# A change to a kernel

A Trainium2 kernel in Tile. Each change is traced through the code before it is run; then its result is given, and at the end why.

## The inputs

The reference program's inputs, by name, type and shape:

~~~text
x: float32 [16, 256, 256]
ctx_1024: float32 [16, 120, 256]
g_xattn: float32 [1]
g_ffn: float32 [1]
L0_xattn_pe: float32 [512, 64]
L0_xattn_W_in: float32 [256, 256]
L0_xattn_b_in: float32 [256]
L0_xattn_g_ln: float32 [256]
L0_xattn_beta_ln: float32 [256]
L0_xattn_Wp1: float32 [64, 320]
L0_xattn_bp1: float32 [320]
L0_xattn_Wp2: float32 [320, 256]
L0_xattn_bp2: float32 [256]
L0_xattn_a: float32 [1]
L0_xattn_g1: float32 [256]
L0_xattn_be1: float32 [256]
L0_xattn_W1a: float32 [256, 512]
L0_xattn_b1a: float32 [512]
L0_xattn_W1b: float32 [512, 256]
L0_xattn_b1b: float32 [256]
L0_xattn_g2: float32 [256]
L0_xattn_be2: float32 [256]
L0_xattn_W2a: float32 [256, 512]
L0_xattn_b2a: float32 [512]
L0_xattn_W2b: float32 [512, 256]
L0_xattn_b2b: float32 [256]
L0_ffn_Wm: float32 [256, 256]
L0_ffn_bm: float32 [256]
L0_ffn_expert_emb: float32 [32, 16]
L0_ffn_W1: float32 [16, 32, 128]
L0_ffn_b1: float32 [16, 128]
L0_ffn_W2: float32 [16, 128, 32]
L0_ffn_b2: float32 [16, 32]
L0_ffn_Wo: float32 [256, 256]
L0_ffn_bo: float32 [256]
~~~

## The kernel

This version passes the check below.

~~~python
from contextlib import ExitStack
from functools import partial
from itertools import chain
import concourse.bass as bass
import concourse.tile as tile
from concourse import mybir
from concourse.masks import make_identity
from concourse._compat import with_exitstack
FP = mybir.dt.float32
FR = mybir.dt.float32r
I32 = mybir.dt.int32
AF = mybir.ActivationFunctionType
ALU = mybir.AluOpType
AX = mybir.AxisListType
PSUM = bass.MemoryType.PSUM
DRAM = bass.MemoryType.DRAM
P = 128
B, L, D = 16, 256, 256
S = 120
SH = S // 2
LF = 512
DPOS = 64
DP1 = DPOS + D
DFF = 2 * D
NM = DFF // P
H, HD, E, I = 8, 32, 16, 128
NT = B * L // P
NB = 8
TB = 512
EPS = 1e-5
PW = 320
CH = 8
NK = D // CH
KST = 3 * HD + 2
GE = 2
AHEAD = 3
LOG2E = 1.4426950408889634
MAGIC = 1.5 * 2**23 + 127
EXP2 = (-0.00132646, 0.00967162, -0.05550735, 0.2402224, -0.69314698)
NH = 4
N1 = 4
BY_SCALAR = 8, 0, 0
FINISH = 8 * 3 * D
ROUTE = 8 * P + 12 * TB + 7 * TB + 4 * P
MLP = 8 * P + 24 * TB + 12 * NM * D
IDLE = 2 * TB
PARTS = 1, 1, 1
HALVES = ("turn", "first", "turn", "first"), ("conv", "second", "conv", "second")
SHARES = ("gpsimd", 0, 3), ("vector", 3, 2), ("vector", 5, 3)
AT = 5, 7
RATE = 2
LATE = 0
SPARSE = 2
LAG = 2
LOAD = E + 2
LASTS = 20, 20
SWITCH = 20, 16
COLS, at = {}, 0
for name, n in (
    ("bp1", 3), ("bp2", 2), ("g1", 2), ("be1", 2), ("b1a", 4), ("g2", 2), ("be2", 2), ("b2a", 4),
    ("bm", 2), ("b2", 16), ("a", 1), ("g_xattn", 1), ("g_ffn", 1),
):
    COLS[name] = at
    at += n
NCOL = at
ROWS_Z = {n: i * D for i, n in enumerate(("b_in", "g_ln", "beta_ln"))}
ROWS = {n: i * D for i, n in enumerate(("b1b", "b2b", "bo"))}
NROW = 3 * D
@with_exitstack
def block_kernel(
    ctx: ExitStack, tc, x, ctx_t, pe_t, cols, rows_z, rows, W_in, Wp1, Wp2, W1a, W1b, W2a, W2b,
    Wm, emb, W1, b1, W2, Wo, out,
):
    nc = tc.nc
    dram = ctx.enter_context(tc.tile_pool(name="dram", bufs=1, space=DRAM))
    base = ctx.enter_context(tc.tile_pool(name="base", bufs=1))
    const = ctx.enter_context(tc.tile_pool(name="const", bufs=1))
    small = ctx.enter_context(tc.tile_pool(name="small", bufs=2))
    x_tiles = x.rearrange("(t p) d -> p t d", p=P)
    out_tiles = out.rearrange("(t p) d -> p t d", p=P)
    cv = const.tile([P, NCOL], FP, name="cv")
    ident = const.tile([P, P], FP, name="ident")
    rev = const.tile([P, E], FP, name="rev")
    Y = const.tile([P, NT, D], FP, name="Y")
    mv1 = const.tile([P, NT, 2], FP, name="mv1")
    mv2 = const.tile([P, NT, 2], FP, name="mv2")
    mv3 = const.tile([P, NT, 2], FP, name="mv3")
    def col(name, i=0, n=P):
        c = COLS[name] + i
        return cv[0:n, c : c + 1]
    def scalar(name, func):
        t = const.tile([P, 1], FP, name=f"s_{name}")
        nc.scalar.activation(t, col(name), func)
        return t
    def split(hi, lo, src, scale, eng=None):
        eng = eng or nc.vector
        eng.tensor_scalar(hi, src, scale, None, ALU.mult)
        nc.vector.scalar_tensor_tensor(lo, src, scale, hi.bitcast(FP), ALU.mult, ALU.subtract)
    def rsqrt_eps(name, v, n, parts=P, twice=False, pool=small):
        m = 2 * n if twice else n
        ve, r, t = (
            pool.tile([P, m], FP, name=f"{name}_{k}", tag=f"{name}_{k}", bufs=2)[0:parts]
            for k in ("ve", "r", "t")
        )
        nc.vector.tensor_scalar(ve[:, 0:n], v, EPS, None, ALU.add)
        if twice:
            nc.vector.tensor_scalar(ve[:, n:], v, 1 + EPS, EPS * EPS, ALU.mult, ALU.add)
        nc.vector.tensor_scalar(
            t.bitcast(I32), ve.bitcast(I32), 1, None, ALU.arith_shift_right
        )
        nc.vector.tensor_scalar(
            r.bitcast(I32), t.bitcast(I32), -1.0, float(0x5F3759DF), ALU.mult, ALU.add
        )
        for _ in range(3):
            nc.vector.scalar_tensor_tensor(t, r, -0.5, r, ALU.mult, ALU.mult)
            nc.vector.tensor_tensor(t, t, ve, ALU.mult)
            nc.vector.scalar_tensor_tensor(r, t, 1.5, r, ALU.add, ALU.mult)
        return r
    def stats(mv, i, src, parts=P):
        st = small.tile([P, 6], FP, name="bn", tag="bn", bufs=4)[0:parts]
        nc.vector.bn_stats(st, src)
        nc.vector.bn_aggr(mv[0:parts, i, :], st)
    def normed(dst, src, mv, t0, r, by_scalar):
        mean = mv[:, t0 : t0 + 4, 0]
        if by_scalar:
            off = small.tile([P, 4], FP, name="off", tag="off", bufs=4)
            nc.vector.scalar_tensor_tensor(off, mean, -1.0, r, ALU.mult, ALU.mult)
        for j in range(4):
            c = slice(j, j + 1)
            if by_scalar:
                nc.scalar.activation(
                    dst[:, j, :], src[:, j, :], AF.Identity, bias=off[:, c], scale=r[:, c]
                )
            else:
                nc.vector.tensor_scalar(
                    dst[:, j, :], src[:, j, :], mean[:, c], r[:, c], ALU.subtract, ALU.mult
                )
    def parted(dst, src, row, n):
        for j in range(0, 4, 4 // n):
            k = slice(j, j + 4 // n)
            nc.gpsimd.tensor_tensor(
                dst[:, k, :], src[:, k, :], row.unsqueeze(1).to_broadcast([P, 4 // n, D]), ALU.add
            )
    def three(out, pairs):
        n = len(pairs)
        for i, ((l_hi, l_lo), (r_hi, r_lo)) in enumerate(pairs):
            for j, (l, r) in enumerate(((l_hi, r_hi), (l_hi, r_lo), (l_lo, r_hi))):
                nc.tensor.matmul(
                    out=out, lhsT=l, rhs=r, start=(i == 0 and j == 0),
                    stop=(i == n - 1 and j == 2),
                )
    def shift_through(ps, w, be, b, dst):
        for m in range(NM):
            for k in range(2):
                nc.tensor.matmul(
                    out=ps[:, m : m + 1], lhsT=w[:, k, bass.ts(m, P)], rhs=col(be, k),
                    start=(k == 0), stop=(k == 1),
                )
            yield
        c = COLS[b]
        nc.vector.tensor_tensor(dst, ps[:, 0:NM], cv[:, c : c + NM], ALU.add)
    def pair(pool, name, shape, bufs=1):
        return tuple(
            pool.tile(shape, FR, name=f"{name}_{k}", tag=f"{name}_{k}", bufs=bufs)
            for k in ("hi", "lo")
        )
    places = [None]
    def turn(job, bank):
        places.append(places.pop(0))
        job.nt = places[0] or pair(base, "nt", [P, 2, TB])
        for k in range(2):
            ps = bank("turn")
            for j in range(4):
                nc.tensor.transpose(ps[:, bass.ts(j, P)], job.n[:, j, bass.ts(k, P)], ident)
            hi, lo = (t[:, k] for t in job.nt)
            nc.scalar.copy(hi, ps)
            nc.vector.tensor_tensor(lo, ps, hi.bitcast(FP), ALU.subtract)
            yield 4 * P
    def project(ps, job, w, m):
        hi, lo = job.nt
        c = bass.ts(m, P)
        three(ps, [((w[0][:, k, c], w[1][:, k, c]), (hi[:, k], lo[:, k])) for k in range(2)])
    behind = {}
    def first(job, bank, w, b, bh, by_table):
        job.s = []
        for m in range(NM):
            ps = bank("first")
            project(ps, job, w, m)
            hi, lo = pair(s_in[0], "s", [P, TB], s_in[1])
            job.s.append((hi, lo))
            f = base.tile([P, TB], FP, name="silu", tag="silu", bufs=2)
            if by_table:
                nc.scalar.activation(hi, ps, AF.Silu, bias=b[:, m : m + 1])
                behind["act"] = nc.scalar.activation(f, ps, AF.Silu, bias=b[:, m : m + 1])
            else:
                nc.scalar.activation(f, ps, AF.Tanh, bias=bh[:, m : m + 1], scale=0.5)
                nc.vector.tensor_scalar(f, f, 0.5, 0.5, ALU.mult, ALU.add)
                nc.vector.scalar_tensor_tensor(f, ps, b[:, m : m + 1], f, ALU.add, ALU.mult)
                nc.vector.tensor_copy(hi, f)
            eng = nc.vector if by_table and m >= NM // 2 else nc.gpsimd
            ins = eng.tensor_tensor(lo, f, hi.bitcast(FP), ALU.subtract)
            if eng is nc.gpsimd:
                behind["pool"] = ins
            yield 6 * TB
    def second(job, bank, v, done, wide):
        s = job.s
        def part(ps, j2, j, k, halves, whole):
            c = bass.ts(2 * j2 + j, P)
            for i, (l, r) in halves:
                nc.tensor.matmul(
                    out=ps[:, j, :], lhsT=s[k][l][:, c], rhs=v[r][:, k],
                    start=(k == 0 and i == 0 and not (whole and j)),
                    stop=(k == NM - 1 and i == 2 and not (whole and not j)),
                )
        halves = tuple(enumerate(((0, 0), (0, 1), (1, 0))))
        def two():
            return bank("second").rearrange("p (j d) -> p j d", j=2)
        if wide:
            both = [two(), two()]
            for k in range(NM):
                for h in (halves[:2], halves[2:]):
                    for j in range(4):
                        part(both[j // 2], j // 2, j % 2, k, h, True)
                if k < NM - 1:
                    yield
            for j2 in range(2):
                done(j2, both[j2])
            yield
            return
        for j2 in range(2):
            ps = two()
            for j in range(2):
                for k in range(NM):
                    part(ps, j2, j, k, halves, False)
                if j == 0:
                    yield 3 * NM * D
            done(j2, ps)
            yield 3 * NM * D
    class Mlp2:
        def __init__(self, i):
            self.i = i
        def norms(self):
            t0 = 4 * self.i
            for j in range(4):
                stats(mv2, t0 + j, Y[:, t0 + j, :])
            self.r = rsqrt_eps("r2", mv2[:, t0 : t0 + 4, 1], 4)
        def prep(self):
            t0 = 4 * self.i
            self.x = base.tile([P, 4, D], FP, name="xr", tag="xr")
            nc.sync.dma_start(self.x, x_tiles[:, t0 : t0 + 4, :])
            self.n = base.tile([P, 4, D], FP, name="n", tag="n")
            normed(self.n, Y[:, t0 : t0 + 4, :], mv2, t0, self.r, self.i < BY_SCALAR[1])
            nc.vector.scalar_tensor_tensor(
                self.x, Y[:, t0 : t0 + 4, :], tgx, self.x, ALU.mult, ALU.add
            )
            parted(self.x, self.x, tb2b, PARTS[0])
        def first(self, bank):
            return first(self, bank, w2, b2f, b2h, self.i < 2)
        def second(self, bank):
            t0 = 4 * self.i
            def done(j2, ps):
                y = Y[:, t0 + 2 * j2 : t0 + 2 * j2 + 2, :]
                nc.vector.scalar_tensor_tensor(
                    y, ps, tgx, self.x[:, 2 * j2 : 2 * j2 + 2, :], ALU.mult, ALU.add
                )
                for j in (t0 + 2 * j2, t0 + 2 * j2 + 1):
                    stats(mv3, j, Y[:, j, :])
            return second(self, bank, v2, done, self.i < 2)
    def exp(d, y, m, p):
        nc.vector.tensor_scalar(y, d, LOG2E, -126.0, ALU.mult, ALU.max)
        nc.vector.tensor_scalar(m, y, MAGIC, None, ALU.add)
        nc.vector.scalar_tensor_tensor(y, m, MAGIC, y, ALU.subtract, ALU.subtract)
        nc.vector.tensor_scalar(m.bitcast(I32), m.bitcast(I32), 23, None, ALU.logical_shift_left)
        nc.vector.tensor_scalar(p, y, EXP2[0], EXP2[1], ALU.mult, ALU.add)
        nc.vector.tensor_tensor(p, p, y, ALU.mult)
        for c in EXP2[2:]:
            nc.vector.scalar_tensor_tensor(p, p, c, y, ALU.add, ALU.mult)
        nc.vector.scalar_tensor_tensor(y, p, 1.0, m, ALU.add, ALU.mult)
    NG = 4 * H
    grp = [P, NG, E]
    g_d = {}
    class Route:
        def __init__(self, i):
            self.i = i
        def norms(self):
            t0 = 4 * self.i
            self.r = rsqrt_eps("r3", mv3[:, t0 : t0 + 4, 1], 4)
        def prep(self):
            t0 = 4 * self.i
            y = Y[:, t0 : t0 + 4, :]
            self.n = base.tile([P, 4, D], FP, name="n", tag="n")
            normed(self.n, y, mv3, t0, self.r, self.i < BY_SCALAR[2])
            parted(y, y, tbo, PARTS[2])
        def first(self, bank):
            self.t = pair(route, "t", [P, 2, TB])
            self.td = dram.tile([2, 2, HD, 4, TB], FP, name="t_d", tag="t_d", bufs=2)
            for q in range(2):
                hi, lo = (t[:, q] for t in self.t)
                ps = bank("first")
                project(ps, self, wm, q)
                nc.scalar.activation(hi, ps, AF.Identity, bias=col("bm", q))
                nc.vector.scalar_tensor_tensor(
                    lo, ps, col("bm", q), hi.bitcast(FP), ALU.add, ALU.subtract
                )
                for k, t in enumerate((hi, lo)):
                    nc.sync.dma_start(
                        self.td[q, k].rearrange("r h t -> h r t"), t.bitcast(FP)
                    )
                yield 6 * TB
        def second(self, bank):
            ps = bank("second")
            pairs = [((bd[0][:, q], bd[1][:, q]), tuple(t[:, q] for t in self.t)) for q in range(2)]
            three(ps, pairs)
            lgt = route.tile([P, TB], FP, name="gt", tag="gt")
            nc.scalar.copy(lgt, ps)
            lg = bank("turn")
            for j in range(4):
                nc.tensor.transpose(lg[:, bass.ts(j, P)], lgt[:, bass.ts(j, P)], ident)
            lg = lg.rearrange("p (j q n) -> p j q n", j=4, q=2)
            lg = lg.rearrange("p j q (g e) -> p (j q g) e", e=E)
            def t3(name):
                return route.tile(grp, FP, name=name, tag=name)
            def t2(name):
                return small.tile([P, NG], FP, name=name, tag=name)
            def wide(t):
                return t.unsqueeze(2).to_broadcast(grp)
            top = t2("top")
            nc.vector.tensor_reduce(top, lg, AX.X, ALU.max)
            d = t3("d")
            nc.vector.tensor_tensor(d, lg, wide(top), ALU.subtract)
            yield 7 * TB
            c, one = t3("c"), t3("one")
            ex = t3("ex")
            if self.i:
                exp(d, ex, c, one)
                yield
            else:
                nc.scalar.activation(ex, d, AF.Exp)
            revb = rev.unsqueeze(1).to_broadcast(grp)
            nc.vector.scalar_tensor_tensor(c, d, 0.0, revb, ALU.is_equal, ALU.mult)
            k1 = t2("k1")
            nc.vector.tensor_reduce(k1, c, AX.X, ALU.max)
            nc.vector.tensor_tensor(one, c, wide(k1), ALU.is_equal)
            yield
            nc.vector.scalar_tensor_tensor(d, one, -3e38, d, ALU.mult, ALU.add)
            nc.vector.tensor_reduce(top, d, AX.X, ALU.max)
            nc.vector.tensor_tensor(c, d, wide(top), ALU.is_equal)
            yield
            nc.vector.tensor_tensor(c, c, revb, ALU.mult)
            nc.vector.tensor_reduce(k1, c, AX.X, ALU.max)
            yield
            total = t2("total")
            nc.vector.tensor_reduce(total, ex, AX.X, ALU.add)
            rden = t2("rden")
            nc.vector.reciprocal(rden, total)
            nc.vector.tensor_tensor(d, c, wide(k1), ALU.is_equal)
            nc.gpsimd.tensor_tensor(one, one, d, ALU.add)
            nc.gpsimd.tensor_tensor(ex, ex, one, ALU.mult)
            nc.gpsimd.tensor_tensor(ex, ex, wide(rden), ALU.mult)
            self.ex = ex
            yield
            yield
        def last(self, bank):
            ex = self.ex
            ps = bank("turn")
            for j in range(4):
                nc.tensor.transpose(
                    ps[:, bass.ts(j, P)],
                    ex[:, 8 * j : 8 * j + 8, :].rearrange("p h e -> p (h e)"), ident,
                )
            gt = route.tile([P, TB], FP, name="gt", tag="gt")
            nc.vector.tensor_copy(gt, ps)
            gd = dram.tile([P, TB], FP, name="g_d", tag="g_d", bufs=2)
            nc.sync.dma_start(gd, gt)
            g_d[self.i] = gd
            yield 4 * P
    def some(gen, n=1):
        for _ in range(n):
            next(gen, None)
    def load_stacks(i, td):
        for q in range(2):
            t = stacks[(2 * i + q) % 3]
            for part, n in ((0, 2), (2 * HD, 1)):
                src = bass.AP(
                    tensor=td.tensor, offset=td.offset + 2 * q * HD * 4 * TB,
                    ap=[[4 * TB, n * HD], [1, 4 * TB]],
                )
                nc.sync.dma_start(
                    t[part : part + n * HD].rearrange("p h t -> p (h t)").bitcast(FP), src
                )
    with ExitStack() as ph:
        banks = {
            name: ph.enter_context(tc.tile_pool(name=f"b_{name}", bufs=2, space=PSUM))
            for name in ("turn", "first", "second", "conv")
        }
        def bank(name):
            return banks[name].tile([P, TB], FP, name=f"b_{name}", tag=f"b_{name}")
        early = ph.enter_context(tc.tile_pool(name="early", bufs=2, side="right"))
        s_in = early, NM + 2
        cst = ph.enter_context(ExitStack())
        conv_p = cst.enter_context(tc.tile_pool(name="conv_p", bufs=1, side="right"))
        front_st = ph.enter_context(ExitStack())
        front = front_st.enter_context(tc.tile_pool(name="front", bufs=1))
        zn = conv_p.tile([S, (D + 1) * B], FP, name="zn")
        w1 = tuple(early.tile([P, 2, DFF], FR, name=f"w1_{k}", bufs=1) for k in ("hi", "lo"))
        v1 = tuple(early.tile([P, NM, D], FR, name=f"v1_{k}", bufs=1) for k in ("hi", "lo"))
        filt_d = dram.tile([D, 2 * PW], FP, name="filt_d")
        xs, hankel = {}, {}
        bc = early.tile([P, NROW], FP, name="bc", bufs=1)
        def row(name):
            return bc[:, ROWS[name] : ROWS[name] + D]
        def load_x(i):
            xs[i] = early.tile([P, 4, D], FP, name="xb", tag="xb", bufs=3)
            queue = nc.gpsimd if 2 <= i <= N1 else nc.sync
            queue.dma_start(xs[i], x_tiles[:, 4 * i : 4 * i + 4, :])
        def hank_tile():
            return conv_p.tile([P, CH * L], FP, name="hk", tag="hk", bufs=NH)
        def load_hankel(n):
            t = hank_tile()[0:S].rearrange("p (c l) -> p c l", c=CH)
            for par in range(2):
                src = bass.AP(
                    tensor=filt_d.tensor,
                    offset=filt_d.offset + n * CH * 2 * PW + par * PW,
                    ap=[[1, SH], [2 * PW, CH], [1, L]],
                )
                nc.sync.dma_start(t[par * SH : (par + 1) * SH], src)
            hankel[n] = t
        def staged(src, k, n, queue):
            t = early.tile([P, 4 * D], FP, name="stage", tag="stage", bufs=2)
            t = t.rearrange("p (k n) -> p k n", n=n)[:, 0:k]
            queue.dma_start(t, src)
            return t
        f1, f2, *f3 = (hank_tile() for _ in range(NH))
        s1 = f1[:, 0 : 3 * LF].rearrange("p (m l) -> p m l", m=3)
        window = f1[:, 3 * LF :]
        pe_sb = f2[0:DPOS, 0:LF]
        wp1 = f2[0:DPOS, LF : LF + DP1]
        wp2 = f2[:, LF + DP1 : LF + DP1 + 3 * D].rearrange("p (m d) -> p m d", m=3)
        nc.sync.dma_start(cv, cols)
        nc.sync.dma_start(pe_sb, pe_t)
        nc.sync.dma_start(wp1, Wp1)
        nc.sync.dma_start(wp2[:, 0:2, :], Wp2[0 : 2 * P, :].rearrange("(c p) n -> p c n", p=P))
        nc.sync.dma_start(wp2[0:DPOS, 2, :], Wp2[2 * P : DP1, :])
        w_in = front.tile([P, 2, D], FP, name="w_in")
        nc.scalar.dma_start(w_in, W_in.rearrange("(c p) n -> p c n", p=P))
        ctx_r = ctx_t.rearrange("(c p) n -> p c n", p=P)
        ctx_sb = [
            t[:, 8 * S * g : 8 * S * (g + 1)].rearrange("p (c n) -> p c n", c=2)
            for t, g in ((f3[0], 0), (f3[0], 1), (f3[1], 0), (f3[1], 1))
        ]
        def load_ctx(g):
            nc.scalar.dma_start(ctx_sb[g], ctx_r[:, :, bass.ts(g, 4 * S)])
        load_ctx(0)
        bz = front.tile([P, 3 * D], FP, name="bz")
        nc.scalar.dma_start(bz, rows_z.partition_broadcast(P))
        load_x(0)
        for g in (1, 2, 3):
            load_ctx(g)
        w1a = staged(W1a.rearrange("(c p) n -> p c n", p=P), 2, DFF, nc.sync)
        nc.scalar.dma_start(bc, rows.partition_broadcast(P))
        w1b = staged(W1b.rearrange("(c p) n -> p c n", p=P), NM, D, nc.sync)
        load_x(1)
        for t, step, start in ((window, 1, 0), (rev, -1, E)):
            nc.gpsimd.iota(
                t, pattern=[[step, t.shape[1]]], base=start, channel_multiplier=0,
                allow_small_or_imprecise_dtypes=True,
            )
        make_identity(nc, ident)
        ones = front.tile([P, 8 * TB // P], FR, name="ones")
        nc.gpsimd.memset(ones.bitcast(FP), 1.0)
        nc.scalar.copy(ones, ones.bitcast(FP))
        unit = dram.tile([P, 8 * TB // P], FP, name="unit")
        nc.scalar.dma_start(unit, ones.bitcast(FP))
        pick = front.tile([2 * HD, S], FR, name="pick")
        nc.gpsimd.memset(pick.bitcast(FP), 0.0)
        for k in (0, HD):
            nc.gpsimd.memset(pick[k : k + 1].bitcast(FP), 1.0)
        nc.scalar.copy(pick, pick.bitcast(FP))
        b_in = front.tile([2 * HD, D], FR, name="b_in")
        nc.vector.tensor_copy(b_in, bz[0 : 2 * HD, 0:D])
        low = slice(HD, 2 * HD)
        nc.vector.tensor_tensor(b_in[low], bz[low, 0:D], b_in[low].bitcast(FP), ALU.subtract)
        nc.gpsimd.memset(zn[:, D * B :], 0.0)
        filt = front.tile([P, 2, 2, PW], FP, name="filt")
        nc.gpsimd.memset(filt, 0.0)
        ea = scalar("a", AF.Exp)
        tgx = scalar("g_xattn", AF.Tanh)
        tgf = scalar("g_ffn", AF.Tanh)
        nea = const.tile([P, 1], FP, name="nea")
        nc.vector.tensor_scalar(nea, ea, -1.0, None, ALU.mult)
        nc.scalar.activation(window, window, AF.Exp, scale=nea)
        for m, n in enumerate((P, P, DPOS)):
            ps = bank("second")
            nc.tensor.matmul(
                out=ps[0:n], lhsT=wp1[:, m * P : m * P + n], rhs=pe_sb, start=True, stop=True
            )
            nc.scalar.activation(s1[0:n, m, :], ps[0:n], AF.Silu, bias=col("bp1", m, n))
        for c in range(2):
            ps = bank("conv")
            for m, n in enumerate((P, P, DPOS)):
                nc.tensor.matmul(
                    out=ps, lhsT=wp2[0:n, m, bass.ts(c, P)], rhs=s1[0:n, m, :],
                    start=(m == 0), stop=(m == 2),
                )
            for par in range(2):
                nc.vector.scalar_tensor_tensor(
                    filt[:, c, par, SH - 1 + par : SH - 1 + par + LF // 2],
                    ps.rearrange("p (m r) -> p r m", r=2)[:, par, :],
                    col("bp2", c),
                    window.rearrange("p (m r) -> p r m", r=2)[:, par, :],
                    ALU.add, ALU.mult,
                )
            nc.sync.dma_start(
                filt_d[bass.ts(c, P), :], filt[:, c].rearrange("p r w -> p (r w)")
            )
        for n in range(NH):
            load_hankel(n)
        zn3 = zn[:, 0 : D * B].rearrange("s (d b) -> s b d", b=B)
        def zrow(name, n):
            o = ROWS_Z[name]
            return bz[0:S, o : o + D].unsqueeze(1).to_broadcast([S, n, D])
        class Context:
            def __init__(self, half):
                self.half = half
            def product(self):
                self.mv = front.tile([P, 8, 2], FP, name="mvz", tag="mvz", bufs=2)
                self.ps = []
                for t in range(4):
                    ps = bank(HALVES[self.half][t]).rearrange("p (j d) -> p j d", j=2)
                    self.ps.append(ps)
                    for j in range(2):
                        out = ps[0:S, j, :]
                        nc.tensor.matmul(out=out, lhsT=pick, rhs=b_in, start=True, stop=False)
                        for k in range(2):
                            nc.tensor.matmul(
                                out=out,
                                lhsT=ctx_sb[2 * self.half + t // 2][
                                    :, k, bass.ts(2 * (t % 2) + j, S)
                                ],
                                rhs=w_in[:, k, :], start=False, stop=(k == 1),
                            )
                    for j in range(2):
                        stats(self.mv, 2 * t + j, ps[0:S, j, :], S)
            def norm(self):
                mean, var = (self.mv[0:S, :, k] for k in range(2))
                rz = rsqrt_eps("rz", var, 8, S, pool=front)
                off = front.tile([P, 8], FP, name="offz", tag="offz", bufs=2)[0:S]
                nc.vector.scalar_tensor_tensor(off, mean, -1.0, rz, ALU.mult, ALU.mult)
                z = f3[self.half][0:S].rearrange("p (b d) -> p b d", d=D)
                for j in range(8):
                    c = slice(j, j + 1)
                    nc.scalar.activation(
                        z[:, j, :], self.ps[j // 2][0:S, j % 2, :], AF.Identity, bias=off[:, c],
                        scale=rz[:, c],
                    )
                for eng, j, n in SHARES:
                    eng = getattr(nc, eng)
                    part = z[:, j : j + n, :]
                    eng.tensor_tensor(part, part, zrow("g_ln", n), ALU.mult)
                    eng.tensor_tensor(
                        zn3[:, 8 * self.half + j : 8 * self.half + j + n, :], part,
                        zrow("beta_ln", n), ALU.add,
                    )
        done_k = 0
        done_b = 0
        class Mlp1:
            def __init__(self, i):
                self.i = i
            def norms(self):
                i = self.i
                if i + 1 < NB and i + 1 not in xs:
                    load_x(i + 1)
                self.x = xb = xs.pop(i)
                t0 = 4 * i
                for j in range(4):
                    stats(mv1, t0 + j, xb[:, j, :])
                var = mv1[:, t0 : t0 + 4, 1]
                self.r = rsqrt_eps("r1", var, 4, twice=True)
            def prep(self):
                i, t0, xb, both = self.i, 4 * self.i, self.x, self.r
                self.n = early.tile([P, 4, D], FP, name="n1", tag="n1")
                normed(self.n, xb, mv1, t0, both[:, 4:8], i >= BY_SCALAR[0])
                normed(xb, xb, mv1, t0, both[:, 0:4], True)
                parted(xb, xb, row("b1b"), PARTS[1])
            def first(self, bank):
                return first(self, bank, w1, b1f, None, True)
            def second(self, bank):
                def done(j2, ps):
                    nonlocal done_b
                    xb = self.x[:, 2 * j2 : 2 * j2 + 2, :]
                    t = 4 * self.i + 2 * j2
                    y = Y[:, t : t + 2, :]
                    d = done_k * CH
                    if d:
                        nc.vector.tensor_tensor(
                            xb[:, :, 0:d], ps[:, :, 0:d], xb[:, :, 0:d], ALU.add
                        )
                        nc.gpsimd.tensor_tensor(
                            y[:, :, 0:d], xb[:, :, 0:d], y[:, :, 0:d], ALU.mult
                        )
                    if d < D:
                        nc.vector.tensor_tensor(y[:, :, d:], ps[:, :, d:], xb[:, :, d:], ALU.add)
                    done_b += 1
                return second(self, bank, v1, done, True)
        y4 = Y.rearrange("p (b h) d -> p h b d", h=2)
        turned = {}
        def conv_mm(k):
            hk = hankel.pop(k)
            ps = bank("conv").rearrange("p (g l) -> p g l", g=2)
            for g in range(2):
                for c in range(4):
                    d = k * CH + 4 * g + c
                    nc.tensor.matmul(
                        out=ps[bass.ts(c, 2 * B), g, :], lhsT=zn[:, d * B : (d + 2) * B],
                        rhs=hk[:, 4 * g + c, :], start=True, stop=True,
                    )
            t = conv_p.tile([P, 2, L], FP, name="cvs", tag="cvs", bufs=2)
            nc.scalar.copy(t, ps)
            turned[k] = t
            if k + NH < NK:
                load_hankel(k + NH)
        def conv_turn(k):
            nonlocal done_k
            t = turned.pop(k)
            ps = bank("turn")
            for h in range(2):
                for g in range(2):
                    nc.tensor.transpose(
                        ps[:, bass.ts(2 * h + g, P)], t[:, g, bass.ts(h, P)], ident
                    )
            v = ps.rearrange("p (h d b) -> p h b d", h=2, d=CH)
            b = done_b
            for h in range(2):
                y = y4[:, h, :, bass.ts(k, CH)]
                if b:
                    nc.vector.tensor_tensor(y[:, 0:b], v[:, h, 0:b], y[:, 0:b], ALU.mult)
                if b < B:
                    nc.vector.tensor_copy(y[:, b:], v[:, h, b:B])
            done_k += 1
        def conv():
            for k in range(NK):
                conv_mm(k)
                if k:
                    conv_turn(k - 1)
                yield
            conv_turn(NK - 1)
            yield
        b1f, b2f, b2h = (const.tile([P, NM], FP, name=n) for n in ("b1f", "b2f", "b2h"))
        def folded(t, g, be, b, w, f):
            for _ in shift_through(bank("first"), t, be, b, f):
                yield
            for k in range(2):
                split(w[0][:, k], w[1][:, k], t[:, k], col(g, k))
        m0 = Mlp1(0)
        fold = folded(w1a, "g1", "be1", "b1a", w1, b1f)
        parts = Context(0), Context(1)
        m0.norms()
        m0.prep()
        parts[0].product()
        parts[0].norm()
        parts[1].product()
        _ = [0 for _ in turn(m0, bank)]
        some(fold, 9)
        parts[1].norm()
        nc.scalar.copy(v1[0], w1b)
        nc.gpsimd.tensor_tensor(v1[1], w1b, v1[0].bitcast(FP), ALU.subtract)
        for _ in m0.first(bank):
            pass
        tb2b = const.tile([P, D], FP, name="tb2b")
        nc.vector.tensor_scalar(tb2b, row("b2b"), tgx, None, ALU.mult)
        tbo = const.tile([P, D], FP, name="tbo")
        nc.vector.tensor_scalar(tbo, row("bo"), tgf, None, ALU.mult)
        front_st.close()
        late = ctx.enter_context(tc.tile_pool(name="late", bufs=1))
        w2 = pair(late, "w2", [P, 2, DFF])
        v2 = pair(late, "v2", [P, NM, D])
        def halves(parts, src):
            with tc.issue_after(behind["act"].ins):
                nc.scalar.copy(parts[0], src)
            with tc.issue_after(behind["pool"].ins):
                nc.gpsimd.tensor_tensor(parts[1], src, parts[0].bitcast(FP), ALU.subtract)
        def early_weights():
            t = staged(W2a.rearrange("(c p) n -> p c n", p=P), 2, DFF, nc.gpsimd)
            yield from folded(t, "g2", "be2", "b2a", w2, b2f)
            nc.vector.tensor_scalar(b2h, b2f, 0.5, None, ALU.mult)
            yield
            t = staged(W2b.rearrange("(c p) n -> p c n", p=P), NM, D, nc.gpsimd)
            halves(v2, t)
            yield
        def units(t):
            nc.sync.dma_start(
                t[3 * HD : KST].rearrange("p h t -> p (h t)").bitcast(FP),
                unit.rearrange("(r p) c -> r (p c)", r=2),
            )
        def late_weights():
            for t in stacks[:2]:
                units(t)
            t = staged(Wm.rearrange("(c p) n -> p c n", p=P), 2, D, nc.sync)
            halves(wm, t)
            t = early.tile([P, 4 * D], FP, name="stage", tag="stage", bufs=2)
            t = t.rearrange("p (q c) -> p q c", c=P)[:, 0:2]
            nc.gpsimd.memset(t, 0.0)
            for q in range(2):
                for g in range(4):
                    nc.sync.dma_start(t[bass.ts(g, HD), q, bass.ts(4 * q + g, E)], emb)
            halves(bd, t)
            yield
            for q in range(2):
                ee = slice(8 * q, 8 * q + 8)
                t = early.tile([P, 4 * D], FP, name="stage", tag="stage", bufs=2)
                t = t.rearrange("p (e i) -> p e i", i=I)[0:KST]
                for g in range(3):
                    nc.sync.dma_start(t[bass.ts(g, HD)], W1[ee].rearrange("e h i -> h e i"))
                for k in range(2):
                    nc.sync.dma_start(
                        t[3 * HD + k : 3 * HD + k + 1], b1[ee].unsqueeze(0)
                    )
                w = wst[0:KST, ee]
                low = slice(2 * HD, KST)
                top = slice(3 * HD, 3 * HD + 1)
                with tc.issue_after(behind["act"].ins):
                    nc.scalar.copy(w, t)
                yield
                with tc.issue_after(behind["pool"].ins):
                    nc.gpsimd.tensor_tensor(w[low], t[low], w[low].bitcast(FP), ALU.subtract)
                yield
                with tc.issue_after(behind["act"].ins):
                    nc.scalar.copy(w[top], t[top])
                yield
            t = staged(Wo.rearrange("(c p) n -> p c n", p=P), 2, D, nc.sync)
            halves(wo, t)
            nc.sync.dma_start(w2s, W2.rearrange("e i o -> i e o"))
            yield
        jobs = [m0] + [Mlp1(i) for i in range(1, NB)]
        route0, mlp20 = Route(0), Mlp2(0)
        for n, job in zip(AT, (mlp20, Mlp2(1))):
            jobs.insert(n, job)
        def routing():
            route0.norms()
            route0.prep()
            yield
            for k, gen in enumerate((turn(route0, bank), route0.first(bank), route0.second(bank))):
                for _ in gen:
                    yield
                if k == 1:
                    load_stacks(0, route0.td)
            for _ in route0.last(bank):
                yield
        side, weights, routed = conv(), early_weights(), None
        since, every = 0, 1
        def mixed(gen, n=9):
            nonlocal since
            for _ in range(n):
                if next(gen, gen) is gen:
                    break
                since += 1
                if since % every == 0:
                    some(side)
                some(weights)
                if routed is not None and since % RATE == 0:
                    some(routed)
        jobs[1].norms()
        jobs[1].prep()
        for n, job in enumerate(jobs):
            nxt = jobs[n + 1 : n + 3]
            soon = nxt[1] if len(nxt) > 1 else None
            here = isinstance(soon, Mlp1) or (isinstance(soon, Mlp2) and n >= N1)
            if here:
                soon.norms()
            ahead = nxt[0].first(bank) if nxt else iter(())
            rest = job.second(bank)
            mixed(rest, 1)
            if nxt:
                mixed(turn(nxt[0], bank))
            for gen in (rest, ahead, rest, ahead):
                mixed(gen, 1)
            mixed(rest)
            if n == N1 - 1:
                some(side, NK + 1)
                cst.close()
                late2 = ctx.enter_context(tc.tile_pool(name="late2", bufs=1))
                route = ctx.enter_context(tc.tile_pool(name="route", bufs=1))
                wm = pair(late2, "wm", [P, 2, D])
                bd = pair(late2, "bd", [P, 2, P])
                wst = late2.tile([P, E, I], FR, name="wst")
                wo = pair(late2, "wo", [P, 2, D])
                w2s = late2.tile([I, E, HD], FP, name="w2s")
                stacks = [late2.tile([P, 4, TB], FR, name=f"stack{k}") for k in range(3)]
                places.append(tuple(stacks[2][:, 2 * k : 2 * k + 2] for k in range(2)))
                side, every = late_weights(), SPARSE
            if soon:
                if not here:
                    soon.norms()
                soon.prep()
            mixed(ahead)
            if n == jobs.index(mlp20) + LATE:
                routed = routing()
        some(routed, 29)
        some(side, 19)
        places[:] = [None]
        units(stacks[2])
    with ExitStack() as ph:
        def open_banks(name):
            pools.pop("aux", None)
            n = 2 if name == "aux" else 1
            pools[name] = sums.enter_context(tc.tile_pool(name=name, bufs=n, space=PSUM))
        pools = {
            name: ph.enter_context(tc.tile_pool(name=name, bufs=2, space=PSUM))
            for name in ("hps", "eo")
        }
        sums = ph.enter_context(ExitStack())
        third = None
        open_banks("aux")
        exps = ph.enter_context(tc.tile_pool(name="exps", bufs=1, side="right"))
        s_in = exps, NM
        combs, gates = {}, {}
        def bank(name):
            pool = pools.get("aux", pools["eo"])
            return pool.tile([P, TB], FP, name="aux", tag="eo" if pool is pools["eo"] else "aux")
        def load_gates(n):
            per = 2 * E // GE
            i, q, e = n // per, n % per // (E // GE), n % (E // GE) * GE
            t = exps.tile([P, GE, TB], FP, name="gates", tag="gates", bufs=4)
            src = bass.AP(
                tensor=g_d[i].tensor, offset=g_d[i].offset + (4 * q * E + e) * TB,
                ap=[[E * TB, 4], [0, HD], [1, GE * TB]],
            )
            nc.sync.dma_start(t.rearrange("p e t -> p (e t)"), src)
            gates[n] = t
        last = None
        def in_order(first, *others):
            nonlocal last
            with ExitStack() as st:
                if last is not None:
                    st.enter_context(tc.issue_after(last.ins))
                last = first()
            with tc.high_priority():
                for f in others:
                    with tc.issue_after(last.ins):
                        last = f()
        def hidden(i, q, e, g2):
            st = stacks[(2 * i + q) % 3]
            nonlocal third
            name = "hps"
            if third is not None:
                if third % 3 == 0:
                    name = "third"
                third += 1
            ps = pools[name].tile([I, 2, TB], FP, name=name, tag=name)
            def product(g):
                return nc.tensor.matmul(
                    out=ps[:, g, :], lhsT=wst[0:KST, e, :], rhs=st[0:KST, 2 * g2 + g, :],
                    start=True, stop=True,
                )
            in_order(*(partial(product, g) for g in range(2)))
            t = exps.tile([I, 2, TB], FP, name="hid", tag="hid", bufs=6)
            nc.scalar.activation(t, ps, AF.Gelu)
            return t
        def combine(n, i, q, e, hid):
            gs = gates[n // GE][:, e % GE, :]
            if e % GE == GE - 1:
                gates.pop(n // GE)
            eo = pools["eo"].tile([P, TB], FP, name="eo", tag="eo")
            def product(g):
                return nc.tensor.matmul(
                    out=eo[bass.ts(g, HD)], lhsT=w2s[:, e, :], rhs=hid[g // 2][:, g % 2, :],
                    start=True, stop=True,
                )
            in_order(*(partial(product, g) for g in range(4)))
            if e == 0:
                combs[i, q] = exps.tile([P, TB], FP, name="comb", tag="comb", bufs=2)
            comb = combs[i, q]
            to = comb if e == 0 else exps.tile([P, TB], FP, name="part", tag="part", bufs=2)
            nc.vector.scalar_tensor_tensor(to, eo, col("b2", e), gs, ALU.add, ALU.mult)
            if e:
                nc.gpsimd.tensor_tensor(comb, comb, to, ALU.add)
            if e == E - 1:
                high, low = combs[i, q] = pair(exps, "split", [P, TB], 2)
                nc.vector.tensor_copy(high, comb)
                eng = nc.gpsimd if i + 1 < NB else nc.vector
                eng.tensor_tensor(low, comb, high.bitcast(FP), ALU.subtract)
        def finish(i):
            comb = [combs.pop((i, q)) for q in range(2)]
            for j2 in range(2):
                t0 = 4 * i + 2 * j2
                ps = bank("second").rearrange("p (j d) -> p j d", j=2)
                for j in range(2):
                    c = bass.ts(2 * j2 + j, P)
                    three(ps[:, j, :], [
                        (tuple(t[:, c] for t in comb[q]), (wo[0][:, q], wo[1][:, q]))
                        for q in range(2)
                    ])
                yy = Y[:, t0 : t0 + 2, :]
                nc.vector.scalar_tensor_tensor(yy, ps, tgf, yy, ALU.mult, ALU.add)
                nc.sync.dma_start(out_tiles[:, t0 : t0 + 2, :], yy)
                yield FINISH // 2
        def pieces(i):
            if i:
                yield from finish(i - 1)
            beside = iter(())
            if i + 1 < NB:
                job = routes[i + 1] = Route(i + 1)
                job.norms()
                job.prep()
                yield from turn(job, bank)
                yield from job.first(bank)
                gates_of = job.second(bank)
                yield next(gates_of)
                beside = chain(gates_of, job.last(bank))
            if i + 2 < NB:
                job = Mlp2(i + 2)
                job.norms()
                job.prep()
                for w in chain(turn(job, bank), job.first(bank), job.second(bank)):
                    yield w + (next(beside, None) or 0)
            for w in beside:
                yield w or IDLE
        routes = {0: route0}
        per = 2 * E
        steps = [(i, q, e) for i in range(NB) for q in range(2) for e in range(E)]
        for n in range(AHEAD):
            load_gates(n)
        hids = {n: [hidden(*steps[n], g2) for g2 in range(2)] for n in range(LAG)}
        for n, step in enumerate(steps):
            i, s = n // per, n % per
            if i < NB - 1 and s in (0, SWITCH[i == NB - 2]) and n:
                sums.close()
                third = None if s == 0 else 0
                open_banks("aux" if s == 0 else "third")
            if s == 0:
                todo, used = pieces(i), 0
                whole = FINISH * (i > 0)
                if i + 1 < NB:
                    whole += ROUTE + (MLP if i + 2 < NB else 4 * IDLE)
            more = n + LAG < len(steps)
            if more:
                hids[n + LAG] = [hidden(*steps[n + LAG], 0)]
            while used * LASTS[i >= NB - 2] < whole * (s + 1):
                w = next(todo, None)
                if w is None:
                    break
                used += w
            if s == LOAD and i + 1 < NB:
                load_stacks(i + 1, routes[i + 1].td)
            combine(n, *step, hids.pop(n))
            if more:
                hids[n + LAG].append(hidden(*steps[n + LAG], 1))
            if n % GE == GE - 1 and n // GE + AHEAD < len(steps) // GE:
                load_gates(n // GE + AHEAD)
        some(finish(NB - 1), 3)
def kernel(**inputs):
    import numpy as np
    import concourse.bacc as bacc
    from concourse.bass_utils import run_bass_kernel_spmd
    given = {k: np.asarray(v) for k, v in inputs.items()}
    xa = {k[len("L0_xattn_") :]: v for k, v in given.items() if k.startswith("L0_xattn_")}
    ff = {k[len("L0_ffn_") :]: v for k, v in given.items() if k.startswith("L0_ffn_")}
    cols = np.zeros((P, NCOL), np.float32)
    def put(name, v):
        v = v.reshape(-1, v.shape[-1]) if v.ndim > 1 else v.reshape(-1, min(P, v.shape[0]))
        cols[: v.shape[1], COLS[name] : COLS[name] + v.shape[0]] = v.T
    put("bp1", xa["bp1"][: 2 * P])
    cols[: DP1 - 2 * P, COLS["bp1"] + 2] = xa["bp1"][2 * P :]
    for name in ("bp2", "g1", "be1", "b1a", "g2", "be2", "b2a"):
        put(name, xa[name])
    put("bm", ff["bm"])
    put("b2", np.tile(ff["b2"], (1, P // HD)))
    rows_z = np.concatenate([xa[k] for k in ("b_in", "g_ln", "beta_ln")])
    rows = np.concatenate([xa["b1b"], xa["b2b"], ff["bo"]])
    for name, v in (("a", xa["a"]), ("g_xattn", given["g_xattn"]), ("g_ffn", given["g_ffn"])):
        cols[:, COLS[name]] = v
    order = [2 * (SH - 1 - p) + par for par in range(2) for p in range(SH)]
    args = {
        "x": given["x"].reshape(B * L, D),
        "ctx_t": given["ctx_1024"][:, order, :].transpose(2, 0, 1).reshape(D, B * S),
        "pe_t": xa["pe"].T,
        "cols": cols,
        "rows_z": rows_z,
        "rows": rows,
        **{k: xa[k] for k in ("W_in", "Wp1", "Wp2", "W1a", "W1b", "W2a", "W2b")},
        "Wm": ff["Wm"],
        "emb": ff["expert_emb"],
        "W1": ff["W1"],
        "b1": ff["b1"],
        "W2": ff["W2"],
        "Wo": ff["Wo"],
    }
    nc = bacc.Bacc("TRN2", target_bir_lowering=False, num_devices=1)
    arrays, aps = {}, []
    for name, a in args.items():
        a = np.ascontiguousarray(a)
        arrays[f"in_{name}"] = a
        aps.append(
            nc.dram_tensor(
                f"in_{name}", a.shape, mybir.dt.from_np(a.dtype), kind="ExternalInput"
            ).ap()
        )
    aps.append(nc.dram_tensor("out_0", (B * L, D), FP, kind="ExternalOutput").ap())
    with tile.TileContext(nc, schedule_with_timeline_sim=True) as tc:
        block_kernel(tc, *aps)
    r = run_bass_kernel_spmd(nc, [arrays], core_ids=[0])
    return r.results[0]["out_0"].reshape(B, L, D)
~~~

## The check

Each version is built for the chip and then run in the instruction-level simulator with its race detector on. The run must end, and the outputs must be finite and agree with the reference within bounds. A version can fail by a data race, a semaphore race, a deadlock, NaN or inf, wrong values, a read of memory that it has not written, or a refusal by the build. The simulator fills memory that was never written with NaN and refuses most reads of bytes that still belong to an earlier tile. Tile gives a tile its slot at its first write; tiles of one tag take their slots in the order in which the code first writes them, while other ready work may be reordered; a deadlock over slots is found when the kernel is built. The race detector takes semaphore waits and drains, with what follows from them, as order. Queue order serves between TensorE's matmuls and transposes, except in the row-tile case below; on another engine it does not order a compute instruction's write after an earlier compute instruction's read, whatever the distance. It also counts as data races, when nothing orders them, two engines on one PSUM bank and 32-partition quadrant, reads included; two matmuls from different row tiles of one tiling mode into one bank and quadrant; and two Pool instructions in which different Q7 cores both read or both write the same 16 partitions, the cores being counted from each operand's start partition. A wait on an engine's compute instruction covers its earlier compute instructions. Most reads of SBUF or PSUM bytes last written under another tensor's name are refused, padding included.

## Change 1, to the kernel above

~~~diff
--- before.py
+++ after.py
@@ -48,7 +48,7 @@
 HALVES = ("turn", "first", "turn", "first"), ("conv", "second", "conv", "second")
 SHARES = ("gpsimd", 0, 3), ("vector", 3, 2), ("vector", 5, 3)
 AT = 5, 7
-RATE = 2
+RATE = 5
 LATE = 0
 SPARSE = 2
 LAG = 2
~~~

### Trace

1. One hunk. `RATE = 2` becomes `RATE = 5`. Only `mixed` uses it: `if routed is not None and since % RATE == 0: some(routed)`. No shape changes. What moves is the place in code order of route0's work among the jobs: base tags `n` and `nt_hi`/`nt_lo` (bufs=1), PSUM tags `turn`, `first`, `second` (bufs=2), `places`, and `load_stacks(0, ...)`.

2. Does routing still finish? For i=0 it yields 1 (prep) + 2 (turn) + 2 (first) + 6 (second) + 1 (last) = 12. `some(routed, 29)` drains whatever remains, so `g_d[0]` and `route0.td` exist before phase two. This closes.

3. The jobs after the inserts at 5 and 7 are m0, M1, M2, M3, M4, mlp20, M5, mlp21, M6, M7. Each trip with a successor counts 1 (rest) + 2 (turn) + 4 (rest, ahead, rest, ahead) + 1 (rest) + 2 (ahead) = 10. First trip: 1..10; trip n=5 ends at 60, and `routed = routing()` is set there. Trip 6 is 61..70, trip 7 is 71..80, trip 8 is 81..90, and the last trip has 4, giving 91..94.

4. Old calls fall at 62 (prep), 64 and 66 (turn), 68 and 70 (first). New calls fall at 65 (prep), 70 (turn k=0), 75 (turn k=1), 80 (first q=0), 85 (first q=1), 90 (load_stacks and the start of second). The route's life now spans the turns of M6 (72, 73) and M7 (82, 83).

5. Tag `n`, bufs=1: does route0.prep at 65 collide with mlp21.n? mlp21's turn reads it at 62 and 63, before 65. The route's own n is read at 70 and 75. No later job takes base `n`, because M6 and M7 use `n1` in early. This closes.

6. Who holds which nt place? After n=3, `places` is [None, S], with S in stacks[2]. `places.append(places.pop(0))` then gives: trip 4 (mlp20) S; trip 5 (M5) base; trip 6 (mlp21) S; route0 at 70 base, through `pair(base, "nt", ...)`; M6 at 72 S; M7 at 82 base. M6 in S follows mlp21, whose last read by `first` is at 70, so S is safe.

7. M7 takes a new base `nt` pair at 82, and `nc.scalar.copy(hi, ps)` is its first write. With bufs=1, that write needs the slot of route0.nt. Which reads of route0.nt are left? `project(ps, self, wm, q)` runs at 80 for q=0 and at 85 for q=1. The q=1 read is later in code than M7's first write. In the old version both reads were over by 70.

8. Can the scheduler simply lift the q=1 matmuls ahead of M7's copy? Their output is `ps = bank("first")`, and tiles of that tag are first written in code order. At count 85 `next(gen)` runs before `some(routed)`. Offset 5 of trip 8 is `ahead`, so M7.first m=0 takes its `first` bank and issues its project first; route0's q=1 takes the next one.

9. The chain follows. M7's m=0 matmuls read M7.nt, so they wait for M7's copies. Those copies wait for the slot of route0.nt. That slot is freed only after the q=1 matmuls of route0. Those make the first write of a `first` tile that comes after M7's m=0 tile, so they wait for M7's m=0 matmuls. The chain is closed. The two buffers of `first` do not open it, since the order of first writes, not the number of free banks, ties it.

10. Might the overlap give wrong values instead? Only S is a fixed tile that would be overwritten in place; the colliding place is the pooled base pair, so Tile holds back the write rather than losing data.

11. Remaining places: the gates and stacks of route 0 are issued late (90 and the drain), but `stacks[:2]` get their units in `late_weights`, and `load_stacks(0, route0.td)` still precedes phase two. `gt` and the `small` tags follow one another inside the route. Nothing fails earlier there.

12. Forecast: the cycle among M7.nt, route0.nt and the `first` tag order depends only on code order, so it is met on every schedule when slots are assigned at build. No competing fault was found; a deadlock over slots is expected.

Verdict before the run: it deadlocks (chance of passing: 4 in 100).

### Result

The version deadlocked.

~~~text
DeadlockException: Deadlock detected!
Tile xr_4180 (needed by I-4181, InstDMACopy from kernel.py::250) is waiting for a slot of tag 'xr' (without tag= or offset=, a tile's tag is its name) of pool 'base' (bufs=1); all of that tag's slots are held by xr_3191.
Tile nt_hi_2717 (needed by I-2724, InstTensorCopy from kernel.py::176) is waiting for a slot of tag 'nt_hi' (without tag= or offset=, a tile's tag is its name) of pool 'base' (bufs=1); all of that tag's slots are held by nt_hi_2503.
If the tiles on a line above must be live at the same time, raise bufs= for their tag or give some of them another tag.
[cut]
~~~

## Trying a fix

Steps 6 to 9 found this fault: nt_hi_2717, needed at line 176, is M7's base place, and nt_hi_2503 is route0's. M7 has to take `stacks[2]`, which M6 stops reading at 80; raising bufs would cost 8 KiB in a nearly full SBUF.

~~~diff
--- before.py
+++ after.py
@@ -771,4 +771,6 @@
             rest = job.second(bank)
             mixed(rest, 1)
+            if n == len(jobs) - 2:
+                places.append(places.pop(0))
             if nxt:
                 mixed(turn(nxt[0], bank))
~~~

The extra rotation before count 82 gives M7 the place in `stacks[2]`, so its copies wait only for M6's matmuls, all earlier in code. The base pair stays with route0 through its read at 85. No space is added, and `RATE` stays 5. The route's `second` bank at 90 falls between the done at 88 and the pair of banks taken at 91. A hidden fault in the later phase is the remaining risk, judged small. Chance of passing: 88 in 100.

The patched version passed the check.

The pass confirms that M7 can use `stacks[2]` after M6 and that no second fault lay behind the first; the patched version was not run on a chip. It cures the fault, keeping `RATE = 5`. It gives up the separate place that let M7's copies overlap M6's last reads. The extra rotation is not the only way to give M7 `stacks[2]`: `LATE = 2`, untested, would put route0's turn at 90, after M7's. The nearly full SBUF was not measured.

## Why change 1 failed

The deciding rule, that tiles of one tag are first written in code order, comes from the stated check. It holds for the one-buffer place and for the `first` banks alike, so a last read that comes later in code than the next user's first write can close a cycle. With `RATE = 2` the q=1 read was at 70, before M7's turn at 82, although both jobs used the `base` place.

On a chip. The build stops while the instructions are being ordered, so no program exists and nothing reaches a chip.

The trace in hindsight. The forecast was right, and by the reported cause. Steps 7 to 9 decided it, and they hold.

Step 5 is false in "No later job takes base `n`": in `pieces`, `Route(1)` and `Mlp2(2)` both take it through `prep`. That does no harm here, since `some(routed, 29)` has by then issued all of route0's reads in code.

The deadlock settles step 8's question: the scheduler did not lift the q=1 product past M7's tile. The trace did not foresee the `xr` wait. It was likely a later job stuck behind the same wedge, which agrees with the patched version passing although only the order of the `nt` places was changed.

To carry over. When a change alters how often an interleaved generator advances, recount where each user of a one-buffer tag makes its last read and where the next user first writes. Then check whether that last read feeds a write into a tile of a shared tag that comes, in code order, after a tile depending on the next user.
